# Computing the last batch's feature projections during the routing phase and keeping them in spent SBUF buffers

A Trainium2 kernel in raw Bass, reviewed for correctness before it was run.

## The reference

~~~python
import numpy as np
import jax
import jax.numpy as jnp
def _softmax(x, axis=-1):
    return jax.nn.softmax(x, axis=axis)
def _gelu(x):
    return jax.nn.gelu(x, approximate=True)
def _silu(x):
    return jax.nn.silu(x)
def _sigmoid(x):
    return jax.nn.sigmoid(x)
def _layernorm(x, axis=-1, eps=1e-05):
    m = jnp.mean(x, axis=axis, keepdims=True)
    v = jnp.var(x, axis=axis, keepdims=True)
    return (x - m) / jnp.sqrt(v + eps)
def _scatter_add(tgt, idx, src, axis=0):
    return tgt.at[idx].add(src)
def _segment_sum(src, seg, n):
    return jax.ops.segment_sum(src, seg, n)
kernel_name = 'mk_prb_d1_jaxref_r8_edb984'
def setup_inputs(seed: int=0):
    np.random.seed(seed)
    _w = jnp.asarray
    def _L0_attn_setup():
        import jax, jax.numpy as jnp
        import numpy as np
        DIM = 128
        NUM_HEADS = 16
        HEAD_DIM = DIM // NUM_HEADS
        NB_FEATURES = 32
        def _kernel_feature_map(x, proj):
            z = jnp.einsum('bhtd,hdf->bhtf', x, proj)
            return jnp.exp(z - jnp.max(z, axis=-1, keepdims=True))
        key = jax.random.key(seed)
        k1, k2, k3, k4, k5 = jax.random.split(key, 5)
        x = jax.random.normal(k1, (4, 512, DIM), dtype=jnp.float32)
        w_qkv = jax.random.normal(k2, (DIM, 3 * DIM), dtype=jnp.float32) / np.sqrt(DIM)
        w_out = jax.random.normal(k3, (DIM, DIM), dtype=jnp.float32) / np.sqrt(DIM)
        b_out = jnp.zeros((DIM,), dtype=jnp.float32)
        proj = 0.05 * jax.random.normal(k4, (NUM_HEADS, HEAD_DIM, NB_FEATURES), dtype=jnp.float32)
        return {'x': x, 'w_qkv': w_qkv, 'w_out': w_out, 'b_out': b_out, 'proj': proj}
    _L0_attn_in = _L0_attn_setup()
    def _L0_ffn_setup():
        import jax, jax.numpy as jnp
        import numpy as np
        B, T, D, E, FF, K = (4, 128, 128, 8, 256, 2)
        SINKHORN_ITERS = 3
        def _sinkhorn(log_alpha, iters=SINKHORN_ITERS):
            for _ in range(iters):
                log_alpha = log_alpha - jax.nn.logsumexp(log_alpha, axis=-1, keepdims=True)
                log_alpha = log_alpha - jax.nn.logsumexp(log_alpha, axis=-2, keepdims=True)
            gates = jnp.exp(log_alpha)
            return gates / (jnp.sum(gates, axis=-1, keepdims=True) + 1e-08)
        key = jax.random.key(seed)
        ks = jax.random.split(key, 7)
        scale = 0.02
        return {'x': jax.random.normal(ks[0], (B, T, D), dtype=jnp.float32), 'router_w': jax.random.normal(ks[1], (E, D), dtype=jnp.float32) * scale, 'router_b': jnp.zeros((E,), dtype=jnp.float32), 'temperature': jnp.ones((1,), dtype=jnp.float32) * 0.5, 'wg': jax.random.normal(ks[2], (E, D, FF), dtype=jnp.float32) * scale, 'wp': jax.random.normal(ks[3], (E, D, FF), dtype=jnp.float32) * scale, 'wo': jax.random.normal(ks[4], (E, FF, D), dtype=jnp.float32) * scale}
    _L0_ffn_in = _L0_ffn_setup()
    _d = {'L0_attn_x': _L0_attn_in['x'], 'L0_attn_w_qkv': _L0_attn_in['w_qkv'], 'L0_attn_w_out': _L0_attn_in['w_out'], 'L0_attn_b_out': _L0_attn_in['b_out'], 'L0_attn_proj': _L0_attn_in['proj'], 'L0_ffn_router_w': _L0_ffn_in['router_w'], 'L0_ffn_router_b': _L0_ffn_in['router_b'], 'L0_ffn_temperature': _L0_ffn_in['temperature'], 'L0_ffn_wg': _L0_ffn_in['wg'], 'L0_ffn_wp': _L0_ffn_in['wp'], 'L0_ffn_wo': _L0_ffn_in['wo']}
    _x0 = _d['L0_attn_x']
    _d['L0_attn_x'] = jax.random.normal(jax.random.fold_in(jax.random.key(seed), 1), (16, 256, 128), dtype=_x0.dtype)
    del _x0
    return _d
def reference(L0_attn_x, L0_attn_w_qkv, L0_attn_w_out, L0_attn_b_out, L0_attn_proj, L0_ffn_router_w, L0_ffn_router_b, L0_ffn_temperature, L0_ffn_wg, L0_ffn_wp, L0_ffn_wo):
    def _L0_attn_ref(x, w_qkv, w_out, b_out, proj):
        import jax, jax.numpy as jnp
        import numpy as np
        DIM = 128
        NUM_HEADS = 16
        HEAD_DIM = DIM // NUM_HEADS
        NB_FEATURES = 32
        def _kernel_feature_map(x, proj):
            z = jnp.einsum('bhtd,hdf->bhtf', x, proj)
            return jnp.exp(z - jnp.max(z, axis=-1, keepdims=True))
        B, T, _ = x.shape
        qkv = x @ w_qkv
        q, k, v = jnp.split(qkv, 3, axis=-1)
        def to_heads(t):
            return t.reshape(B, T, NUM_HEADS, HEAD_DIM).transpose(0, 2, 1, 3)
        q, k, v = (to_heads(q), to_heads(k), to_heads(v))
        q_prime = _kernel_feature_map(q, proj)
        k_prime = _kernel_feature_map(k, proj)
        kv = jnp.einsum('bhtf,bhtd->bhfd', k_prime, v)
        k_sum = jnp.sum(k_prime, axis=2)
        z = 1.0 / (jnp.einsum('bhtf,bhf->bht', q_prime, k_sum) + 1e-06)
        out = jnp.einsum('bhtf,bhfd,bht->bhtd', q_prime, kv, z)
        out = out.transpose(0, 2, 1, 3).reshape(B, T, DIM)
        return out @ w_out + b_out
    def _L0_ffn_ref(x, router_w, router_b, temperature, wg, wp, wo):
        import jax, jax.numpy as jnp
        import numpy as np
        B, T, D, E, FF, K = (4, 128, 128, 8, 256, 2)
        SINKHORN_ITERS = 3
        def _sinkhorn(log_alpha, iters=SINKHORN_ITERS):
            for _ in range(iters):
                log_alpha = log_alpha - jax.nn.logsumexp(log_alpha, axis=-1, keepdims=True)
                log_alpha = log_alpha - jax.nn.logsumexp(log_alpha, axis=-2, keepdims=True)
            gates = jnp.exp(log_alpha)
            return gates / (jnp.sum(gates, axis=-1, keepdims=True) + 1e-08)
        temp = jnp.maximum(temperature, 0.1)
        scores = (jnp.einsum('btd,ed->bte', x, router_w) + router_b) / temp
        gates = _sinkhorn(scores)
        topk_vals, topk_idx = jax.lax.top_k(gates, K)
        topk_gates = topk_vals / (jnp.sum(topk_vals, axis=-1, keepdims=True) + 1e-08)
        g = jax.nn.relu(jnp.einsum('btd,edf->btef', x, wg))
        p = jnp.einsum('btd,edf->btef', x, wp)
        all_out = jnp.einsum('btef,efd->bted', g * p, wo)
        gathered = jnp.take_along_axis(all_out, topk_idx[..., None], axis=2)
        expert_out = jnp.sum(gathered * topk_gates[..., None], axis=2)
        return x + expert_out
    x = L0_attn_x
    xn = _layernorm(x, axis=-1)
    x = x + _L0_attn_ref(xn, L0_attn_w_qkv, L0_attn_w_out, L0_attn_b_out, L0_attn_proj) + _L0_ffn_ref(xn, L0_ffn_router_w, L0_ffn_router_b, L0_ffn_temperature, L0_ffn_wg, L0_ffn_wp, L0_ffn_wo)
    return x
_drawn_inputs = setup_inputs
def setup_inputs(seed=0):
    import zlib
    import numpy as np
    out = dict(_drawn_inputs(seed))
    spreads = {'L0_attn_b_out': (0.0, 0.465), 'L0_ffn_router_b': (0.0, 0.8)}
    factors = {'L0_attn_proj': 64.0,
     'L0_ffn_router_w': 8.0,
     'L0_ffn_wg': 8.0,
     'L0_ffn_wp': 8.0,
     'L0_ffn_wo': 8.0,
     'L0_attn_w_qkv': 4.113,
     'L0_attn_w_out': 4.08}
    for name, (base, spread) in spreads.items():
        noise = np.random.default_rng([zlib.crc32(name.encode()), seed]).standard_normal(out[name].shape)
        drawn = base * np.exp(spread * noise) if base else spread * noise
        out[name] = jnp.asarray(drawn.astype(out[name].dtype))
    for name, factor in factors.items():
        out[name] = (out[name] * factor).astype(out[name].dtype)
    return out
~~~

## The kernel before

This version passed the check below.

Parts that the change does not touch are left out, as marked.

~~~python
from contextlib import ExitStack
import concourse.bass as bass
from concourse import mybir
F32 = mybir.dt.float32
F32R = mybir.dt.float32r
I32 = mybir.dt.int32
ALU = mybir.AluOpType
ACT = mybir.ActivationFunctionType
AX_X = mybir.AxisListType.X
P = 128
LN_EPS = 1e-5
DEN_EPS = 1e-6
GATE_EPS = 1e-8
SQRT_TABLE = "sqrt_and_others"
EXP_LN_TABLE = "natural_log_exp_and_others"
def build_program(nc, x, wqT, wkT, wv, w_out, b_out, proj, router_wT, router_b, temperature, w_expert, out):
    D = wv.shape[0]
    NT = x.shape[1] // D
    NB = NT // 2
    HEADS, F = 16, proj.shape[1]
    HD = D // HEADS
    E = router_wT.shape[1]
    FF = w_expert.shape[2] // 3
    FC = FF // P
    FEAT = HEADS * F
    CH = FEAT // P
    HC = HEADS // CH
    VC = HC * HD
    AUG = VC + HC
    TOPK = 2
    ST = 256
    SLOT_TILES = (NT * P * TOPK - E) // ST + E
    FULL = (NT * P * TOPK // P - E) // 2
    HALVES = (NT * P * TOPK + E * (P - 1)) // P - 2 * FULL
    UNITS = FULL + HALVES
    RETURNS = 2 * FULL + HALVES
    LOOP = 6
    GROUP = 4
    NG = NT // GROUP
    BY_ACT = 2
    EARLY = 13
    FLIGHT = 4
    SETTLED = 24
    YR = 16
    POOL_GROUPS = (1, 4)
    UP = 3
    CONSTS = 14
    DX = D + 16
    SPARE = SLOT_TILES * ST
    ROWS = SPARE + ST
    TOKENS = NT * P
    slots_x = nc.dram_tensor("slots_x", [ROWS, DX], F32, kind="Internal").ap()
    units = nc.dram_tensor("units", [UNITS, 2], I32, kind="Internal").ap()
    rows_y = nc.dram_tensor("rows_y", [SLOT_TILES * ST + TOPK * TOKENS, D], F32, kind="Internal").ap()
    with ExitStack() as ctx:
        def sb(name, shape, dt=F32):
            return ctx.enter_context(nc.sbuf_tensor(name, shape, dt))
        def sem(name):
            return ctx.enter_context(nc.semaphore(name))
# ... lines 60 to 88 left out
        shift = sb("shift", [P, NT])
        neg_max = [sb(f"neg_max{n}", [P, HEADS]) for n in range(4)]
        z_sb = [sb(f"z_sb{n}", [P, FEAT]) for n in range(4)]
        feat = [[sb(f"feat{i}_{n}", [P, FEAT]) for n in range(4)] for i in range(2)]
        kv_sb = [sb(f"kv_sb{i}", [P, CH, AUG]) for i in range(2)]
        qT_sb = [sb(f"qT_sb{h}", [P, CH * P]) for h in range(2)]
        den = sb("den", [P, 2 * CH, HC])
        inv_den = sb("inv_den", [P, 2 * CH, HC])
        att = sb("att", [P, 2 * P])
        attT = sb("attT", [P, 2 * P])
        W = NT * E
        scores = sb("scores", [P, W])
        row_max, row_sum, row_ln = (sb(n, [P, NT]) for n in ("row_max", "row_sum", "row_ln"))
        row_shift, row_exp, row_log = (sb(n, [P, W]) for n in ("row_shift", "row_exp", "row_log"))
        col_negmax, col_sum, col_share = (sb(n, [P, 1]) for n in ("col_negmax", "col_sum", "col_share"))
        col_exp, col_scaled = (sb(n, [P, 2 * P]) for n in ("col_exp", "col_scaled"))
        col_inv, row_inv = col_exp[:, 0:P], row_ln
        gate_exp = sb("gate_exp", [P, W])
        gate_sum, gate_inv, best_rank = (sb(n, [P, NT]) for n in ("gate_sum", "gate_inv", "best_rank"))
        top = [sb(f"top{k}", [P, NT]) for k in range(TOPK)]
        chosen = [sb(f"chosen{k}", [P, W]) for k in range(TOPK)]
        ranked = sb("ranked", [P, W])
        mask = sb("mask", [P, W], F32R)
        top_sum, top_inv = sb("top_sum", [P, NT]), sb("top_inv", [P, NT])
        second_weight = sb("second_weight", [P, NT])
        prefix, start = (sb(n, [P, E, NT]) for n in ("prefix", "start"))
        position, picked = sb("position", [P, W]), [sb(f"picked{k}", [P, W]) for k in range(TOPK)]
        padded_i, whole_i = sb("padded_i", [P, E], I32), sb("whole_i", [P, E], I32)
        end_slot, first_slot = (sb(n, [P, E]) for n in ("end_slot", "first_slot"))
# ... lines 118 to 138 left out
        bank = [ctx.enter_context(nc.psum_tensor(f"bank{i}", [P, 512], F32)) for i in range(8)]
        V_BANK, Z_BANK, QT_BANK, KV_BANK, ROUTE_BANK = 0, 1, 5, 6, 7
        XT_BANK, UP_BANK, Y_BANK = 0, 2, 6
        ND = CH * AUG
        x_landed = [sem(f"x_landed{g}") for g in range(NG)]
        feature_weights_landed, weights_landed, zeros_landed = (
            sem(n) for n in ("feature_weights_landed", "weights_landed", "zeros_landed"))
        zeros_set, consts_set, ident_set, chunk_mask_set = (
            sem(n) for n in ("zeros_set", "consts_set", "ident_set", "chunk_mask_set"))
        head_set, proj_landed = sem("head_set"), sem("proj_landed")
        stats_done, moments_done, std_done, rstd_done, shift_done = (
            sem(n) for n in ("stats_done", "moments_done", "std_done", "rstd_done", "shift_done"))
        xn_by_pool, xn_by_act = sem("xn_by_pool"), sem("xn_by_act")
        xnT_ready, xnT_copied, scores_ready, base_added = (
            sem(n) for n in ("xnT_ready", "xnT_copied", "scores_ready", "base_added"))
        diag_ready, w_feat_ready, w_feat_copied = sem("diag_ready"), sem("w_feat_ready"), sem("w_feat_copied")
        w_feat_split, xnT_rounded, xnT_split = sem("w_feat_split"), sem("xnT_rounded"), sem("xnT_split")
        z_ready, z_negmax, z_shifted, feat_ready = (
            sem(n) for n in ("z_ready", "z_negmax", "z_shifted", "feat_ready"))
        v_ready, v_copied, ones_set, kv_ready, kv_masked = (
            sem(n) for n in ("v_ready", "v_copied", "ones_set", "kv_ready", "kv_masked"))
        qT_ready, qT_copied, nd_ready, den_step, att_ready = (
            sem(n) for n in ("qT_ready", "qT_copied", "nd_ready", "den_step", "att_ready"))
        attT_ready, attT_copied, proj_ready, acc_added = (
            sem(n) for n in ("attT_ready", "attT_copied", "proj_ready", "acc_added"))
        route_step = sem("route_step")
# ... lines 165 to 188 left out
        N_FEATURE_WEIGHTS, N_WEIGHTS = 3, 5
# ... lines 190 to 193 left out
        def by_expert(t):
            return t[:, :].rearrange("p (e i) -> p i e", e=E)
        def wide(t, n):
            return t[:, :].unsqueeze(2).broadcast_to([P, t.shape[1], n])
        def over_tiles(t, n):
# ... lines 199 to 207 left out
        def v_bank(g):
            return bank[(KV_BANK, V_BANK)[g % 2]]
        def qT_bank(h):
            return (QT_BANK, ROUTE_BANK)[h]
        def by_half(t):
            return t.rearrange("p (h c) -> p h c", h=2)
        def late(v, n):
            return not isinstance(v, int) or v >= n
        def attend_early(step):
            for b in range(EARLY):
                step(b, b // 2, b % 2, tail=b > 0)
        def tile_split_in(b):
            k = b - (EARLY - 1 - UP)
            return k if 0 <= k < UP else None
        def attend_late(step):
            for b in range(EARLY, NB + 1):
                step(b, b // 2, b % 2, front=b + 1 < NB, back=b < NB)
        def ahead(n, q, r):
            return LOOP * q + r + n, q + (r + n) // LOOP, (r + n) % LOOP
        def kv_bank(b):
            return bank[Z_BANK if isinstance(b, int) and b == NB - 1 else KV_BANK]
        def nd(b):
            return kv_bank(b)[:, ND:ND + 2 * CH * AUG].rearrange("p (c a) -> p c a", a=AUG)
        def xT_bank(r):
            return bank[XT_BANK + r % 2][:, 0:ST]
        def up_bank(half, r):
            return bank[UP_BANK + 2 * half + r % 2]
        def y_bank(r, t):
            return bank[Y_BANK + r % 2][:, t * D:(t + 1) * D]
        def y_tile(r, t):
            return xn[:, 2 * (r % YR) + t, 0:D]
        def y_plane(k, g):
            whole = (xn, w_tile)[k][:, :, :].rearrange("p j d -> p (j d)")
            return whole[:, g * GROUP * D:(g + 1) * GROUP * D]
        def in_token_order(t, col):
            return t[:, :, col].rearrange("p (n two) -> p two n", two=2)
        def in_routing_order(t):
            return t[:, :].rearrange("p (two n) -> p two n", two=2)
        DVE_GROUPS = tuple(g for g in range(NG) if g not in POOL_GROUPS)
# ... lines 247 to 276 left out
        def _(sp):
            for g in range(NG):
                cols = slice(g * GROUP * D, (g + 1) * GROUP * D)
                sp.dma_start(acc[:, g * GROUP:(g + 1) * GROUP, :].rearrange("p j d -> p (j d)"),
                             x[:, cols]).then_inc(x_landed[g], 16)
            for dst, src in ((wv_sb[:, :], wv), (w_out_sb[:, :], w_out), (b_out_sb[:, :], b_out.broadcast_to([P, D])),
                             (router_b_sb[:, :], router_b.broadcast_to([P, E])),
# ... lines 284 to 286 left out
            ZR = ROWS // P
# ... lines 288 to 338 left out
            for n, g in enumerate(POOL_GROUPS):
                store_group(sp, g, added_by_pool, n)
            sp.wait_ge(out_stored, 16 * (NG + 1))
        @block.gpsimd
        def _(pool):
            def row_after(k, first, end):
                pool.iota(xn[:, first:end, D], pattern=[[1, end - first]], base=SPARE + k * TOKENS + first,
                          channel_multiplier=NT, allow_small_or_imprecise_dtypes=True).then_inc(meta_set, 1)
            def second_choice(first, end, part):
                for i in range(FLIGHT):
# ... lines 349 to 366 left out
            pool.memset(earlier[:, :], 1.0).then_inc(zeros_set, 1)
            pool.memset(scan_keep[:, :, :], 1.0).then_inc(zeros_set, 1)
            pool.wait_ge(zeros_set, 5)
            pool.affine_select(out=ident[:, :], in_=ident[:, :], compare_op=ALU.not_equal, fill=1.0, base=0,
# ... lines 371 to 377 left out
            pool.iota(spare_row[:, :], pattern=[[P, RETURNS]], base=0, channel_multiplier=1,
                      allow_small_or_imprecise_dtypes=True).then_inc(consts_set, 1)
            pool.memset(scan_keep[:, :, 0:1], 0.0).then_inc(consts_set, 1)
            pool.iota(rank_of_expert[:, :], pattern=[[-1, E]], base=E, channel_multiplier=0,
                      allow_small_or_imprecise_dtypes=True).then_inc(consts_set, 1)
            pool.iota(unit_lines[:, 0:1], pattern=[[0, 1]], base=0, channel_multiplier=ST,
                      allow_small_or_imprecise_dtypes=True).then_inc(consts_set, 1)
            pool.iota(unit_lines[:, 1:2], pattern=[[0, 1]], base=FULL * P, channel_multiplier=P,
                      allow_small_or_imprecise_dtypes=True).then_inc(consts_set, 1)
            pool.memset(shift_of_part[:, 2 * E:2 * E + 1], float(2 * ROWS)).then_inc(consts_set, 1)
            pool.memset(expert_step_of_part[:, :], 1.0).then_inc(consts_set, 1)
# ... lines 389 to 398 left out
            for g in range(NG):
                cols = slice(g * GROUP * P, (g + 1) * GROUP * P)
                pool.wait_ge(xnT_copied, g + 1)
                pool.tensor_copy(by_token_tile(xnT_high[:, cols]), xnT_group(g)).then_inc(xnT_rounded, 1)
                pool.wait_ge(xnT_rounded, g + 1)
                pool.tensor_tensor(by_token_tile(xnT_low[:, cols]), xnT_group(g), by_token_tile(xnT_high[:, cols].bitcast(F32)),
                                   ALU.subtract)\
                    .then_inc(xnT_split, 1)
            def set_ones(g):
                pool.wait_ge(v_ready, g + 1)
                pool.wait_ge(xnT_split, g + 1)
                pool.memset(v_group(g)[:, :, VC:AUG], 1.0).then_inc(ones_set, 1)
            def half_tile(n):
                return n // 2, slice(n % 2 * D // 2, (n % 2 + 1) * D // 2)
            def add_xn(n):
                j, cols = half_tile(n)
                pool.tensor_tensor(acc[:, j, cols], acc[:, j, cols], xn[:, j, cols], ALU.add).then_inc(base_added, 1)
            def add_bias(n):
                j, cols = half_tile((n + 4 * (EARLY - 1)) % (2 * NT))
                pool.tensor_tensor(acc[:, j, cols], acc[:, j, cols], b_out_sb[:, cols], ALU.add).then_inc(bias_added, 1)
            pool.wait_ge(weights_landed, 16 * N_WEIGHTS)
            pool.wait_ge(xn_by_pool, NG)
            pool.wait_ge(xn_by_act, NG)
            for g in range(NG - 2):
                set_ones(g)
            pool.wait_ge(gates_ready, 1)
            parts = by_tile(gate_exp)
            for n in range(3):
# ... lines 427 to 429 left out
                to = to[:, :].rearrange("p (i e) -> p i e", e=half)
                pool.tensor_tensor(to, parts[:, :, 0:half], parts[:, :, half:2 * half], ALU.add).then_inc(gates_summed, 1)
                parts = to
            pool.wait_ge(gates_summed, 3)
# ... lines 434 to 450 left out
            for k in range(TOPK):
                pool.wait_ge(slots_ready, k + 1)
                for j in range(NT):
                    i = routing_tile(j)
                    n = k * NT + j
                    if k == 1 and j == 0:
                        second_choice(0, SETTLED, 0)
                    if k == 1 and j == SETTLED:
                        second_choice(SETTLED, NT, 1)
                    if n >= FLIGHT:
                        pool.wait_ge(scattered[n % FLIGHT], 16 * (n // FLIGHT))
                    add_xn(n)
                    pool.indirect_dma_start(slots_x, bass.IndirectOffsetOnAxis(slot_i[k][:, i:i + 1], 0),
                                            xn[:, j, :], None).then_inc(scattered[n % FLIGHT], 16)
            spent = [t[:, :] for t in (scores, row_shift, row_exp, row_log, col_exp, col_scaled, gate_exp, ranked, position,
                                       *picked, *chosen)] + [scan_keep[:, :, :].rearrange("p e i -> p (e i)")]
            def fill_gap(n):
                if n < 2 * NT:
                    add_bias(n)
                else:
                    pool.tensor_tensor(spent[n - 2 * NT][:, 0:D // 2], b_out_sb[:, 0:D // 2], b_out_sb[:, D // 2:D], ALU.add)
            def send_rows(k):
                pool.wait_ge(rows_numbered, k + 1)
                pool.wait_ge(y_scaled, k + 1)
                for t in range(halves(k)):
# ... lines 476 to 489 left out
        def _(pe):
            def feature_weights():
                pe.wait_ge(feature_weights_landed, 16 * N_FEATURE_WEIGHTS)
                pe.wait_ge(diag_ready, 1)
                diag = proj_diag[:, :, :].rearrange("p h f -> p (h f)")
                pe.matmul(bank[2][:, :], wkT_sb[:, :], diag, start=True, stop=True).then_inc(w_feat_ready, 1)
                pe.matmul(bank[3][:, :], wqT_sb[:, :], diag, start=True, stop=True).then_inc(w_feat_ready, 1)
            def keep_warm(n, free_bank):
                for _ in range(n):
                    pe.matmul(bank[free_bank][:, 0:P], ones[:, :], ones[:, :], start=True, stop=True)
# ... lines 500 to 515 left out
            pe.wait_ge(consts_set, 2)
            keep_warm(20, 4)
            feature_weights()
            pe.wait_ge(ident_set, 1)
            for g in range(NG):
                keep_warm(2, 4)
                transposes(g)
                if g >= 1:
                    router(g - 1)
            def xT(t, f, half):
                return t[:, (2 * f + half) * P:(2 * f + half + 1) * P]
            def z(n, f):
                if n == 0:
                    pe.wait_ge(xnT_split, f // 2 + 1)
                if late(f, 1):
                    pe.wait_ge(z_shifted, 4 * f + n - 3)
                to, half, qk = bank[Z_BANK + n][:, :], n % 2, n // 2
                pe.matmul(to, xT(xnT_high, f, half), w_feat_high[:, qk, :], start=True, stop=False)
                pe.matmul(to, xT(xnT_high, f, half), w_feat_low[:, qk, :], start=False, stop=False)
                pe.matmul(to, xT(xnT_low, f, half), w_feat_high[:, qk, :], start=False, stop=True).then_inc(z_ready, 1)
            def values(g):
                if g == 0:
                    pe.wait_ge(weights_landed, 16 * N_WEIGHTS)
                if g >= 2:
                    pe.wait_ge(v_copied, g - 1)
                for t in range(GROUP):
                    mm = pe.matmul(v_bank(g)[:, t * P:(t + 1) * P], xnT(g * GROUP + t), wv_sb[:, :], start=True, stop=True)
                mm.then_inc(v_ready, 1)
            def kv(b, par):
                pe.wait_ge(feat_ready, 4 * b + 2)
                pe.wait_ge(v_copied, NG - 1 if b == 0 else NG)
                pe.wait_ge(ones_set, b // 2 + 1)
                if isinstance(b, int) and b == NB - 1:
                    pe.wait_ge(z_shifted, 4 * b + 1)
                elif late(b, 1):
                    pe.wait_ge(att_ready, b)
                if isinstance(b, int) and b == EARLY:
                    pe.wait_ge(y_scaled, UNITS)
                for c in range(CH):
# ... lines 555 to 557 left out
                mm.then_inc(kv_ready, 1)
            def qT(h, b, par):
                pe.wait_ge(feat_ready, 4 * b + 3 + h)
                if h == 1:
                    pe.wait_ge(positions_set, 1)
                    if late(b, 1):
                        pe.wait_ge(qT_copied, 2 * b)
                elif late(b, 2):
                    pe.wait_ge(acc_added, b - 1)
                for c in range(CH):
                    mm = pe.transpose(bank[qT_bank(h)][:, c * P:(c + 1) * P],
                                      feat[par][2 + h][:, c * P:(c + 1) * P], ident[:, :])
                mm.then_inc(qT_ready, 1)
            def numden(b, par):
                pe.wait_ge(qT_copied, 2 * b + 2)
                pe.wait_ge(kv_masked, b + 1)
                for h in range(2):
                    for c in range(CH):
                        at = ND + (h * CH + c) * AUG
                        mm = pe.matmul(kv_bank(b)[:, at:at + AUG], qT_sb[h][:, c * P:(c + 1) * P],
                                       kv_sb[par][:, c, :], start=True, stop=True)
                mm.then_inc(nd_ready, 1)
            def attention_T(b):
                pe.wait_ge(att_ready, b + 1)
                for h in range(2):
                    mm = pe.transpose(bank[V_BANK][:, (2 + h) * P:(3 + h) * P], att[:, h * P:(h + 1) * P],
                                      ident[:, :])
                mm.then_inc(attT_ready, 1)
            def project(b, last):
                pe.wait_ge(attT_copied, b + 1)
                pe.wait_ge(acc_added, NB - 1) if last else pe.wait_ge(qT_copied, 2 * b + 3)
                for h in range(2):
                    mm = pe.matmul(bank[QT_BANK][:, h * P:(h + 1) * P], attT[:, h * P:(h + 1) * P],
                                   w_out_sb[:, :], start=True, stop=True)
                mm.then_inc(proj_ready, 1)
            def rows_to_columns():
                pe.wait_ge(row_normed, 1)
                for h in range(2):
                    mm = pe.transpose(bank[ROUTE_BANK][:, h * P:(h + 1) * P], row_log[:, h * P:(h + 1) * P], ident[:, :])
                mm.then_inc(cols_in, 1)
            def columns_to_rows():
# ... lines 599 to 609 left out
            def counts():
                pe.wait_ge(mask_ready, 1)
                pe.matmul(bank[ROUTE_BANK][:, 0:W], earlier_r[:, :], mask[:, :], start=True, stop=True)
                pe.matmul(bank[ROUTE_BANK][:, W:2 * W], ones_r[:, :], mask[:, :], start=True, stop=True)\
                    .then_inc(counts_ready, 1)
            def route():
                router(NG - 1)
                pe.wait_ge(w_feat_split, 2)
                z(0, 0)
# ... lines 619 to 622 left out
                z(2, 0)
                values(2)
                columns_to_rows()
                z(3, 0)
                values(3)
                column_totals(1)
                values(4)
                values(5)
                column_totals(2)
                values(6)
                values(7)
            def step(b, b_half, par, front=True, back=True, tail=True):
                f = b + 1
                if front:
                    z(0, f)
                    z(1, f)
                if back:
                    kv(b, par)
                if not front and back:
                    qT(0, b, par)
                    qT(1, b, par)
                    keep_warm(6, Z_BANK + 1)
                    attention_T(b - 1)
                    numden(b, par)
                    project(b - 1, last=False)
                    keep_warm(6, Z_BANK + 1)
                    return
                if tail:
                    attention_T(b - 1)
                if back:
                    qT(0, b, par)
                whole = isinstance(b, int) and b == 0
                if whole:
                    pe.wait_ge(v_copied, NG)
                    keep_warm(9, V_BANK)
                    counts()
                if front:
                    z(2, f)
                if whole:
                    z(3, f)
                    keep_warm(8, V_BANK)
                if back:
                    qT(1, b, par)
                if isinstance(b, int) and b == 1:
                    pe.wait_ge(z_shifted, 4 * f)
                    keep_warm(6, Z_BANK + 3)
                if front and not whole:
                    z(3, f)
                if tail:
                    project(b - 1, last=not back)
                if back:
                    numden(b, par)
            route()
            attend_early(step)
            def rows_T(k, q, r):
                pe.wait_ge(rows_landed[r], 16 * (q + 1))
                if late(k, 2):
                    pe.wait_ge(xT_low_ready, k - 1)
                for t in range(halves(k)):
                    mm = pe.transpose(xT_bank(r)[:, t * P:(t + 1) * P], x_tile[r][:, t, 0:D], ident[:, :])
                mm.then_inc(xT_ready, 1)
            def up(k, q, r):
# ... lines 685 to 687 left out
                if late(k, 2):
                    pe.wait_ge(hidden_ready, k - 1)
                for half in range(2):
                    for c in range(FC):
                        cols = slice(half * FF + c * P, half * FF + (c + 1) * P)
                        rows = slice(0, halves(k) * P)
                        to = up_bank(half, r)[:, c * ST:c * ST + halves(k) * P]
                        pe.matmul(to, w_high[n][:, cols], xT_high[n][:, rows], start=True, stop=False)
                        pe.matmul(to, w_high[n][:, cols], xT_low[n][:, rows], start=False, stop=False)
# ... lines 697 to 731 left out
        def _(act):
# ... lines 733 to 748 left out
            def copy_xnT(g):
                act.wait_ge(xnT_ready, g + 1)
                act.copy(xnT_group(g), by_token_tile(bank[g % 2][:, :])).then_inc(xnT_copied, 1)
            for g in range(NG + 2):
                if g < NG:
                    root(g)
                if 1 <= g <= NG:
                    normalise(g - 1)
                if g >= 2:
                    copy_xnT(g - 2)
            act.preload_act_table_set(EXP_LN_TABLE)
            def features(n, f, par):
                act.wait_ge(z_shifted, 4 * f + n + 1)
                if late(f, 2):
                    if n < 2:
                        act.wait_ge(kv_ready, f - 1)
                    else:
                        act.wait_ge(qT_ready, 2 * f - 4 + n - 1)
                act.activation(feat[par][n][:, :], z_sb[n][:, :], ACT.Exp).then_inc(feat_ready, 1)
            def copy_values(g):
                act.wait_ge(v_ready, g + 1)
                act.wait_ge(xnT_split, g + 1)
                act.copy(v_group(g)[:, :, 0:VC], v_bank(g)[:, :].rearrange("p (b v) -> p b v", v=VC)).then_inc(v_copied, 1)
            def copy_qT(h, b):
                act.wait_ge(qT_ready, 2 * b + h + 1)
                if late(b, 1):
                    act.wait_ge(nd_ready, b)
                act.copy(qT_sb[h][:, :], bank[qT_bank(h)][:, :]).then_inc(qT_copied, 1)
            def copy_attT(b):
                act.wait_ge(attT_ready, b + 1)
                if late(b, 1):
                    act.wait_ge(proj_ready, b)
                act.copy(attT[:, :], bank[V_BANK][:, 2 * P:4 * P]).then_inc(attT_copied, 1)
            def route():
                act.wait_ge(row_shifted, 1)
                act.activation(row_exp[:, :], row_shift[:, :], ACT.Exp).then_inc(row_exped, 1)
                act.wait_ge(row_summed, 1)
                act.activation(row_ln[:, :], row_sum[:, :], ACT.Ln).then_inc(row_lned, 1)
                features(0, 0, 0)
                copy_values(0)
                act.wait_ge(col_maxed, 1)
                act.activation(col_exp[:, :], bank[ROUTE_BANK][:, 0:W], ACT.Exp, bias=col_negmax[:, :],
                               accum_out=col_sum[:, :]).then_inc(col_summed, 1)
                features(1, 0, 0)
                for g in range(1, 4):
                    copy_values(g)
                features(2, 0, 0)
                for g in range(4, NG):
                    copy_values(g)
                features(3, 0, 0)
            def step(b, b_half, par, front=True, back=True, tail=True):
                f, f_par = b + 1, 1 - par
                if tile_split_in(b) is not None:
                    weights_high(tile_split_in(b), 0, tile_split_in(b))
                whole = isinstance(b, int) and b == 0
                both = whole or back and not front
                if both:
                    copy_qT(0, b)
                    copy_qT(1, b)
                if front:
                    features(0, f, f_par)
                    features(1, f, f_par)
                if back and not both:
                    copy_qT(0, b)
                if tail:
                    copy_attT(b - 1)
                if back and not both:
                    copy_qT(1, b)
                if front:
                    features(2, f, f_par)
                    features(3, f, f_par)
            def rows_high(k, q, r):
                act.wait_ge(xT_ready, k + 1)
                if late(k, UP):
                    act.wait_ge(up_ready, 2 * (k - UP + 1))
                act.copy(xT_high[r % UP][:, 0:halves(k) * P], xT_bank(r)[:, 0:halves(k) * P]).then_inc(xT_high_ready, 1)
            def weights_high(k, q, r):
                act.wait_ge(w_landed[r], 16 * (q + 1))
                act.copy(w_high[r % UP][:, :], w_tile[:, r, 0:2 * FF]).then_inc(w_high_ready, 1)
            def relu(k, q, r):
                act.wait_ge(up_ready, 2 * k + 1)
# ... lines 830 to 864 left out
            for b in range(NB - 2, NB):
                act.wait_ge(added_by_dve, TOPK * (len(DVE_GROUPS) - 1) + 1 + b - (NB - 2) + 1)
                act.dma_start(out[:, 2 * b * D:2 * (b + 1) * D], acc[:, 2 * b:2 * b + 2, :].rearrange("p j d -> p (j d)"))\
                    .then_inc(out_stored, 16)
        @block.vector
        def _(dve):
# ... lines 871 to 893 left out
            dve.wait_ge(head_set, 3)
            dve.tensor_tensor(proj_diag[:, :, :], over_tiles(proj_sb, HEADS), wide(head_of_row, F), ALU.mult)\
                .then_inc(diag_ready, 1)
            for g in range(NG + 1):
                if g < NG:
                    statistics(g)
                if g >= 1:
                    scale_and_shift(g - 1)
            for n in range(2):
                dve.wait_ge(w_feat_ready, n + 1)
                dve.tensor_copy(w_feat_high[:, n, :], bank[2 + n][:, :]).then_inc(w_feat_copied, 1)
            for n in range(2):
                dve.wait_ge(w_feat_copied, n + 1)
                dve.tensor_tensor(w_feat_low[:, n, :], bank[2 + n][:, :], w_feat_high[:, n, :].bitcast(F32),
                                  ALU.subtract).then_inc(w_feat_split, 1)
            def args(n):
                return bank[Z_BANK + n][:, :].rearrange("p (h f) -> p h f", f=F)
            def z_max(n, f):
                dve.wait_ge(z_ready, 4 * f + n + 1)
                dve.tensor_reduce(neg_max[n][:, :], args(n), AX_X, ALU.max, negate=True).then_inc(z_negmax, 1)
            def z_shift(n, f):
                dve.wait_ge(z_negmax, 4 * f + n + 1)
                if late(f, 1):
                    dve.wait_ge(feat_ready, 4 * f + n - 3)
                dve.tensor_tensor(z_sb[n][:, :].rearrange("p (h f) -> p h f", f=F), args(n), wide(neg_max[n], F),
                                  ALU.add).then_inc(z_shifted, 1)
            def mask_kv(b, par):
                dve.wait_ge(kv_ready, b + 1)
                if late(b, 2):
                    dve.wait_ge(nd_ready, b - 1)
                dve.tensor_tensor(kv_sb[par][:, :, :], kv_bank(b)[:, 0:CH * AUG].rearrange("p (c a) -> p c a", c=CH),
                                  over_tiles(chunk_mask, CH), ALU.mult).then_inc(kv_masked, 1)
            def denominators(b):
                dve.wait_ge(nd_ready, b + 1)
# ... lines 928 to 952 left out
            def choose(k, values):
# ... lines 954 to 957 left out
                settle(dve.tensor_tensor(by_tile(chosen[k]), by_tile(ranked), wide(best_rank, E), ALU.is_equal))
            def row_shares(src, to, n):
                settle(dve.tensor_reduce(row_sum[:, :], src, AX_X, ALU.add))
                settle(dve.reciprocal(row_inv[:, :], row_sum[:, :]))
                dve.tensor_tensor(by_tile(to), src, wide(row_inv, E), ALU.mult).then_inc(rows_scaled, 1)
            def column_shares(to, n):
                dve.wait_ge(cols_totalled, n)
                dve.wait_ge(rows_scaled, n)
                settle(dve.reciprocal(col_inv, bank[ROUTE_BANK][:, (n - 1) * P:n * P]))
                return dve.tensor_tensor(by_half(to[:, :]), by_half(row_exp[:, :]), col_inv.unsqueeze(1).broadcast_to([P, 2, P]), ALU.mult)
            def route():
                dve.wait_ge(scores_ready, NG)
                settle(dve.scalar_tensor_tensor(
                    by_tile(scores), bank[ROUTE_BANK][:, 0:W].rearrange("p (i e) -> p i e", e=E),
# ... lines 972 to 976 left out
                dve.wait_ge(row_exped, 1)
                dve.tensor_reduce(row_sum[:, :], by_tile(row_exp), AX_X, ALU.add).then_inc(row_summed, 1)
                z_shift(0, 0)
                dve.wait_ge(row_lned, 1)
# ... lines 981 to 989 left out
                settle(dve.reciprocal(col_share[:, :], col_sum[:, :]))
                dve.tensor_scalar(col_scaled[:, :], col_exp[:, :], col_share[:, :], None, ALU.mult).then_inc(col_normed, 1)
                z_max(2, 0)
                dve.wait_ge(rows_in, 1)
# ... lines 994 to 997 left out
                z_max(3, 0)
                column_shares(gate_exp, 2).then_inc(gates_ready, 1)
                dve.wait_ge(gates_ready, 1)
                choose(0, gate_exp)
                settle(dve.scalar_tensor_tensor(rest[:, :], chosen[0][:, :], -4.0, gate_exp[:, :], ALU.mult, ALU.add))
                choose(1, rest)
                dve.tensor_tensor(by_expert(mask), by_tile(chosen[0]), by_tile(chosen[1]), ALU.add).then_inc(mask_ready, 1)
                z_shift(3, 0)
                invert_gates()
# ... lines 1007 to 1033 left out
            def number_units(part_of_work):
# ... lines 1035 to 1058 left out
                elif part_of_work == 5:
# ... lines 1060 to 1062 left out
                    dve.tensor_copy(unit_i[:, 1:2], unit_expert[:, :]).then_inc(experts_ready, 1)
            def step(b, b_half, par, front=True, back=True, tail=True):
                f = b + 1
                divides = tail and not (isinstance(b, int) and b in (1, EARLY))
# ... lines 1067 to 1157 left out
            add_projection(NB - 1)
            dve.wait_ge(acc_added, NB)
            for n in range(len(DVE_GROUPS) - 1):
                combine_group(n)
            combine(dve, 0, NG - 1, added_by_dve, len(DVE_GROUPS) - 1)
            dve.wait_ge(plane_landed[1][NG - 1], 16)
            dve.wait_ge(added_by_dve, TOPK * (len(DVE_GROUPS) - 1) + 1)
            for h in range(2):
                half = slice(h * GROUP // 2 * D, (h + 1) * GROUP // 2 * D)
                tiles = acc[:, (NG - 1) * GROUP + 2 * h:(NG - 1) * GROUP + 2 * h + 2, :].rearrange("p j d -> p (j d)")
                dve.tensor_tensor(tiles, y_plane(1, NG - 1)[:, half], tiles, ALU.add).then_inc(added_by_dve, 1)
def kernel(L0_attn_x, L0_attn_w_qkv, L0_attn_w_out, L0_attn_b_out, L0_attn_proj, L0_ffn_router_w, L0_ffn_router_b,
           L0_ffn_temperature, L0_ffn_wg, L0_ffn_wp, L0_ffn_wo):
# ... lines 1171 to 1174 left out
    B, T, D = x.shape
    NT = B * T // P
    w_qkv = np.asarray(L0_attn_w_qkv)
    wg, wp, wo = (np.asarray(a) for a in (L0_ffn_wg, L0_ffn_wp, L0_ffn_wo))
    E, _, FF = wg.shape
# ... lines 1180 to 1195 left out
    args = [nc.dram_tensor(n, a.shape, mybir.dt.from_np(a.dtype), kind="ExternalInput").ap() for n, a in arrays.items()]
    out = nc.dram_tensor("out_dram", (P, NT * D), F32, kind="ExternalOutput").ap()
# ... lines 1198 to 1202 left out
~~~

## The change

The feature-map arguments of the last batch (f = 15) are multiplied early, partly in gaps where the tensor engine only kept itself warm. The scalar engine copies them to SBUF, into `proj_diag` and three pairs of routing buffers that are no longer needed. The final attention steps then read these copies, so PE skips `z(n, 15)` near the end and the vector engine need not wait for it. Filler matmuls are redistributed, and Pool's scratch list drops the six buffers that now hold live data.

~~~diff
--- before.py
+++ after.py
@@ -96,13 +96,15 @@
         inv_den = sb("inv_den", [P, 2 * CH, HC])
         att = sb("att", [P, 2 * P])
         attT = sb("attT", [P, 2 * P])
         W = NT * E
-        scores = sb("scores", [P, W])
+        scores_shift, exp_log, cols = (sb(n, [P, 2 * W]) for n in ("scores_shift", "exp_log", "cols"))
+        scores, row_shift = scores_shift[:, 0:W], scores_shift[:, W:2 * W]
+        row_exp, row_log = exp_log[:, 0:W], exp_log[:, W:2 * W]
+        col_exp, col_scaled = cols[:, 0:W], cols[:, W:2 * W]
+        z_kept = [proj_diag[:, :, :].rearrange("p h f -> p (h f)"), scores_shift[:, :], exp_log[:, :], cols[:, :]]
         row_max, row_sum, row_ln = (sb(n, [P, NT]) for n in ("row_max", "row_sum", "row_ln"))
-        row_shift, row_exp, row_log = (sb(n, [P, W]) for n in ("row_shift", "row_exp", "row_log"))
         col_negmax, col_sum, col_share = (sb(n, [P, 1]) for n in ("col_negmax", "col_sum", "col_share"))
-        col_exp, col_scaled = (sb(n, [P, 2 * P]) for n in ("col_exp", "col_scaled"))
         col_inv, row_inv = col_exp[:, 0:P], row_ln
         gate_exp = sb("gate_exp", [P, W])
         gate_sum, gate_inv, best_rank = (sb(n, [P, NT]) for n in ("gate_sum", "gate_inv", "best_rank"))
         top = [sb(f"top{k}", [P, NT]) for k in range(TOPK)]
@@ -151,8 +153,9 @@
         xn_by_pool, xn_by_act = sem("xn_by_pool"), sem("xn_by_act")
         xnT_ready, xnT_copied, scores_ready, base_added = (
             sem(n) for n in ("xnT_ready", "xnT_copied", "scores_ready", "base_added"))
         diag_ready, w_feat_ready, w_feat_copied = sem("diag_ready"), sem("w_feat_ready"), sem("w_feat_copied")
+        kept_z_ready, kept_z_copied = sem("kept_z_ready"), sem("kept_z_copied")
         w_feat_split, xnT_rounded, xnT_split = sem("w_feat_split"), sem("xnT_rounded"), sem("xnT_split")
         z_ready, z_negmax, z_shifted, feat_ready = (
             sem(n) for n in ("z_ready", "z_negmax", "z_shifted", "feat_ready"))
         v_ready, v_copied, ones_set, kv_ready, kv_masked = (
@@ -223,8 +226,12 @@
             for b in range(EARLY, NB + 1):
                 step(b, b // 2, b % 2, front=b + 1 < NB, back=b < NB)
         def ahead(n, q, r):
             return LOOP * q + r + n, q + (r + n) // LOOP, (r + n) % LOOP
+        def kept_z_bank(n):
+            return bank[(QT_BANK, QT_BANK, QT_BANK, V_BANK)[n]]
+        def kept(f):
+            return isinstance(f, int) and f == NB - 1
         def kv_bank(b):
             return bank[Z_BANK if isinstance(b, int) and b == NB - 1 else KV_BANK]
         def nd(b):
             return kv_bank(b)[:, ND:ND + 2 * CH * AUG].rearrange("p (c a) -> p c a", a=AUG)
@@ -461,10 +468,9 @@
                         pool.wait_ge(scattered[n % FLIGHT], 16 * (n // FLIGHT))
                     add_xn(n)
                     pool.indirect_dma_start(slots_x, bass.IndirectOffsetOnAxis(slot_i[k][:, i:i + 1], 0),
                                             xn[:, j, :], None).then_inc(scattered[n % FLIGHT], 16)
-            spent = [t[:, :] for t in (scores, row_shift, row_exp, row_log, col_exp, col_scaled, gate_exp, ranked, position,
-                                       *picked, *chosen)] + [scan_keep[:, :, :].rearrange("p e i -> p (e i)")]
+            spent = [t[:, :] for t in (gate_exp, ranked, position, *picked, *chosen)] + [scan_keep[:, :, :].rearrange("p e i -> p (e i)")]
             def fill_gap(n):
                 if n < 2 * NT:
                     add_bias(n)
                 else:
@@ -532,8 +538,20 @@
                 to, half, qk = bank[Z_BANK + n][:, :], n % 2, n // 2
                 pe.matmul(to, xT(xnT_high, f, half), w_feat_high[:, qk, :], start=True, stop=False)
                 pe.matmul(to, xT(xnT_high, f, half), w_feat_low[:, qk, :], start=False, stop=False)
                 pe.matmul(to, xT(xnT_low, f, half), w_feat_high[:, qk, :], start=False, stop=True).then_inc(z_ready, 1)
+            def keep_z(n):
+                f, half, qk = NB - 1, n % 2, n // 2
+                pe.wait_ge(xnT_split, NG)
+                if n == 1:
+                    pe.wait_ge(kept_z_copied, 1)
+                if n == 2:
+                    pe.wait_ge(kept_z_copied, 2)
+                    pe.wait_ge(qT_copied, 1)
+                to = kept_z_bank(n)[:, :]
+                pe.matmul(to, xT(xnT_high, f, half), w_feat_high[:, qk, :], start=True, stop=False)
+                pe.matmul(to, xT(xnT_high, f, half), w_feat_low[:, qk, :], start=False, stop=False)
+                pe.matmul(to, xT(xnT_low, f, half), w_feat_high[:, qk, :], start=False, stop=True).then_inc(kept_z_ready, 1)
             def values(g):
                 if g == 0:
                     pe.wait_ge(weights_landed, 16 * N_WEIGHTS)
                 if g >= 2:
@@ -563,8 +581,10 @@
                     if late(b, 1):
                         pe.wait_ge(qT_copied, 2 * b)
                 elif late(b, 2):
                     pe.wait_ge(acc_added, b - 1)
+                else:
+                    pe.wait_ge(kept_z_copied, (2, 4)[b])
                 for c in range(CH):
                     mm = pe.transpose(bank[qT_bank(h)][:, c * P:(c + 1) * P],
                                       feat[par][2 + h][:, c * P:(c + 1) * P], ident[:, :])
                 mm.then_inc(qT_ready, 1)
@@ -578,8 +598,10 @@
                                        kv_sb[par][:, c, :], start=True, stop=True)
                 mm.then_inc(nd_ready, 1)
             def attention_T(b):
                 pe.wait_ge(att_ready, b + 1)
+                if isinstance(b, int) and b == 0:
+                    pe.wait_ge(kept_z_copied, 4)
                 for h in range(2):
                     mm = pe.transpose(bank[V_BANK][:, (2 + h) * P:(3 + h) * P], att[:, h * P:(h + 1) * P],
                                       ident[:, :])
                 mm.then_inc(attT_ready, 1)
@@ -628,21 +650,24 @@
                 column_totals(1)
                 values(4)
                 values(5)
                 column_totals(2)
+                keep_z(0)
                 values(6)
                 values(7)
+                keep_z(1)
             def step(b, b_half, par, front=True, back=True, tail=True):
                 f = b + 1
-                if front:
+                multiplied = front and not kept(f)
+                if multiplied:
                     z(0, f)
                     z(1, f)
                 if back:
                     kv(b, par)
                 if not front and back:
                     qT(0, b, par)
+                    keep_warm(3, Z_BANK + 2)
                     qT(1, b, par)
-                    keep_warm(6, Z_BANK + 1)
                     attention_T(b - 1)
                     numden(b, par)
                     project(b - 1, last=False)
                     keep_warm(6, Z_BANK + 1)
@@ -653,26 +678,32 @@
                     qT(0, b, par)
                 whole = isinstance(b, int) and b == 0
                 if whole:
                     pe.wait_ge(v_copied, NG)
-                    keep_warm(9, V_BANK)
+                    keep_warm(3, V_BANK)
                     counts()
-                if front:
+                if multiplied:
                     z(2, f)
                 if whole:
                     z(3, f)
-                    keep_warm(8, V_BANK)
+                    keep_z(2)
+                    keep_z(3)
                 if back:
                     qT(1, b, par)
                 if isinstance(b, int) and b == 1:
                     pe.wait_ge(z_shifted, 4 * f)
                     keep_warm(6, Z_BANK + 3)
-                if front and not whole:
+                if multiplied and not whole:
                     z(3, f)
                 if tail:
                     project(b - 1, last=not back)
+                if whole:
+                    pe.wait_ge(kept_z_copied, 3)
+                    keep_warm(3, QT_BANK)
                 if back:
                     numden(b, par)
+                if isinstance(f, int) and f == NB - 1:
+                    keep_warm(3, Z_BANK + 2)
             route()
             attend_early(step)
             def rows_T(k, q, r):
                 pe.wait_ge(rows_landed[r], 16 * (q + 1))
@@ -768,8 +799,11 @@
             def copy_values(g):
                 act.wait_ge(v_ready, g + 1)
                 act.wait_ge(xnT_split, g + 1)
                 act.copy(v_group(g)[:, :, 0:VC], v_bank(g)[:, :].rearrange("p (b v) -> p b v", v=VC)).then_inc(v_copied, 1)
+            def copy_kept_z(n):
+                act.wait_ge(kept_z_ready, n + 1)
+                act.copy(z_kept[n], kept_z_bank(n)[:, :]).then_inc(kept_z_copied, 1)
             def copy_qT(h, b):
                 act.wait_ge(qT_ready, 2 * b + h + 1)
                 if late(b, 1):
                     act.wait_ge(nd_ready, b)
@@ -792,10 +826,14 @@
                 features(1, 0, 0)
                 for g in range(1, 4):
                     copy_values(g)
                 features(2, 0, 0)
-                for g in range(4, NG):
+                for g in range(4, NG - 2):
                     copy_values(g)
+                copy_kept_z(0)
+                for g in range(NG - 2, NG):
+                    copy_values(g)
+                copy_kept_z(1)
                 features(3, 0, 0)
             def step(b, b_half, par, front=True, back=True, tail=True):
                 f, f_par = b + 1, 1 - par
                 if tile_split_in(b) is not None:
@@ -803,8 +841,11 @@
                 whole = isinstance(b, int) and b == 0
                 both = whole or back and not front
                 if both:
                     copy_qT(0, b)
+                    if whole:
+                        copy_kept_z(2)
+                        copy_kept_z(3)
                     copy_qT(1, b)
                 if front:
                     features(0, f, f_par)
                     features(1, f, f_par)
@@ -905,18 +946,21 @@
             for n in range(2):
                 dve.wait_ge(w_feat_copied, n + 1)
                 dve.tensor_tensor(w_feat_low[:, n, :], bank[2 + n][:, :], w_feat_high[:, n, :].bitcast(F32),
                                   ALU.subtract).then_inc(w_feat_split, 1)
-            def args(n):
-                return bank[Z_BANK + n][:, :].rearrange("p (h f) -> p h f", f=F)
+            def args(n, f):
+                return (z_kept[n] if kept(f) else bank[Z_BANK + n][:, :]).rearrange("p (h f) -> p h f", f=F)
             def z_max(n, f):
-                dve.wait_ge(z_ready, 4 * f + n + 1)
-                dve.tensor_reduce(neg_max[n][:, :], args(n), AX_X, ALU.max, negate=True).then_inc(z_negmax, 1)
+                if kept(f):
+                    dve.wait_ge(kept_z_copied, 4)
+                else:
+                    dve.wait_ge(z_ready, 4 * f + n + 1)
+                dve.tensor_reduce(neg_max[n][:, :], args(n, f), AX_X, ALU.max, negate=True).then_inc(z_negmax, 1)
             def z_shift(n, f):
                 dve.wait_ge(z_negmax, 4 * f + n + 1)
                 if late(f, 1):
                     dve.wait_ge(feat_ready, 4 * f + n - 3)
-                dve.tensor_tensor(z_sb[n][:, :].rearrange("p (h f) -> p h f", f=F), args(n), wide(neg_max[n], F),
+                dve.tensor_tensor(z_sb[n][:, :].rearrange("p (h f) -> p h f", f=F), args(n, f), wide(neg_max[n], F),
                                   ALU.add).then_inc(z_shifted, 1)
             def mask_kv(b, par):
                 dve.wait_ge(kv_ready, b + 1)
                 if late(b, 2):
~~~

## The check

The check is the build for the chip, then a run in the instruction-level simulator with its race detector on. The run must end, and the outputs must be finite and agree with the reference within bounds. The ways it can end:

A. it passes
B. a data race: two accesses to the same memory (SBUF, PSUM or DRAM) that nothing orders, a PSUM bank conflict among them
C. a semaphore race: a wait that different increments can meet, or an increment or clear that is not ordered with a wait and can change what the wait sees
D. deadlock or hang: instructions wait on each other for ever, whether the build finds the cycle, the simulator stops, or the run times out
E. NaN or inf turns up in an output or on the way
F. wrong values: finite, but they differ from the reference by more than the check allows
G. a read of memory that was never written or still holds another tile's data, or an access out of bounds
H. the build refuses the kernel: no space, an operand or instruction that the hardware rules do not allow, or a check of the builder such as low-precision accumulation
I. the chip stops the program with an error

## The review, before the run

The sizes are NT = 32, NB = 16, NG = 8, W = 256 and FEAT = 512. Each `z_kept` entry is therefore exactly [128, 512]. A full PSUM bank also holds 512 fp32 values.

**Banks of the early products.** `keep_z(0..2)` use bank 5 and `keep_z(3)` uses bank 0.
- Nothing visible uses bank 5 before `keep_z(0)`. `keep_z(1)` waits for `kept_z_copied` 1.
- `qT(0, 0)` takes the new `else` and waits for `(2, 4)[0]` = 2.
- `keep_z(2)` waits for `kept_z_copied` 2 and `qT_copied` 1. The filler on `QT_BANK` waits for 3, and `qT(0, 1)` waits for 4.
- `keep_z(3)` follows PE's own `pe.wait_ge(v_copied, NG)`, so `copy_values(7)` has left bank 0. The next write there, `attention_T(0)`, waits for `kept_z_copied` 4.

The page "PSUM — Partial Sum Buffer" of the Trainium skill makes concurrent engine access to one bank and quadrant an error. Every handover here is covered.

**Progress.**
- On ACT the route order is `copy_values(4, 5)`, kept 0, `copy_values(6, 7)`, kept 1, `features(3)`.
- PE's `values(6)` and `values(7)` need `v_copied` 5 and 6, both reached before kept 0.
- In step 0, ACT does `copy_qT(0)`, kept 2, kept 3, `copy_qT(1)`. PE does `qT(0)`, `keep_z(2)`, `keep_z(3)`, `qT(1)`. The orders agree.
- Pool reaches `xnT_split` 8 before its `set_ones` waits, so that wait closes no cycle.

**Counts.** `z_ready` now ends at 60, and `z_max` waits for at most 4·14 + 3 + 1 = 60. `z_negmax`, `z_shifted` and `feat_ready` still reach 64. Both kept semaphores reach 4, each from one engine in order.

**Storage taken over.**
- `proj_diag`: its PE readers precede `keep_z(0)` in PE order, and ACT waits for that matmul's increment.
- `scores_shift`: the row pass ends before `col_maxed`, which ACT awaits. `keep_z(1)` also follows `column_totals(2)`.
- `exp_log` and `cols`: `column_shares(gate_exp, 2)` reads `row_exp` and `col_inv`. It finishes before `z_shift(3, 0)`, and `features(3, 0, 0)` waits for `z_shifted` 4 before kept 2 and 3 are copied.

**Waits that disappeared with `z(n, 15)`.**
- The new filler on bank 3 in step 14 has no wait of its own. `qT(1, 14)` has already waited for `feat_ready` 60, which implies `z_shifted` 60, so the vector reads of bank 3 are done.
- In step 15, `kv(15)` still waits for `z_shifted` 61 before it uses bank 1.
- `z_max(n, 15)` overwrites `neg_max[n]` without the old path through PE. The earlier reader, `z_shift(n, 14)`, is on the same in-order engine. Later own-engine waits on `z_negmax` separate the two.
- `z_shift(n, 15)` still guards `z_sb` with `feat_ready`.

**Pool scratch.** FULL = 28 and HALVES = 15, so RETURNS = 71. One `fill_gap` per return gives 71 − 64 = 7 extra fillers, and the new list has 8 entries. The buffers now written (`ranked`, `position`, `picked`, `chosen`) are routing data. By then Pool has waited for both `slots_ready` values, `rows_numbered` and `y_scaled`.

**Layouts and numerics.** The slices remain contiguous in the free dimension and the helpers only slice and rearrange. The high/low triple matmul is the same, followed by what should be an fp32 copy. The vector add now reads two SBUF tensors, both starting at partition 0, which avoids the quadrant hazard in "VectorE: DVE Perf Modes" of the Trainium skill. The new outer name `cols` is shadowed only by locals.

**Least trusted place.** This is the early overwrite of `scores_shift` by `copy_kept_z(1)`. It can run while the vector engine is still in `choose(...)`. The declaration of `rest` and the targets of Pool's gate sums are not shown. If either aliased `scores` or `row_shift`, this would be a race. Nothing visible says so, and the author copies the still-live pairs later on purpose.

Chances: A 80%, B 10%, C 1%, D 3%, E 1%, F 2%, G 1%, H 2%, I 0%.

Forecast: A

## The result

The version passed the check. It also gave the right result on a Trainium2 chip.

## Which parts matter

Each of these was run through the same check:

- the change without its part at lines 807 to 918 (from `copy_qT(1, b)`) of the kernel before: deadlocked ("DeadlockException: Deadlock detected! / simulate(): machine quiescent with 23 timeline(s) still parked — deadlock: /   core 0 I-108: parked on SemWait { wait: SyncWait { sync_type: semaphore, id: 175, ant_name: Some("experts_ready"), wait_mode: sem_ge_imm, wait_value: Some(2), wait_reg: None }, receive_overhead_ns: 0 }")

## Why

The version holds because each early product has a one-way handover from PE to ACT to the vector engine, and, as far as the printed lines show, each reused bank or buffer has a wait or an in-order engine behind it.

**Bank 5, used three times.** `keep_z(0)`, `keep_z(1)` and `keep_z(2)` all write `QT_BANK`. `keep_z(1)` waits for `kept_z_copied` 1. `qT(0, 0)` waits for `(2, 4)[0]` = 2. `keep_z(2)` waits for `kept_z_copied` 2 and `qT_copied` 1, so ACT has taken both the kept copy and the transposed queries. `qT(0, 1)` waits for 4. Without the `else` wait, `qT(0, 0)` could overwrite kept product 1 before ACT read it (not run).

**Bank 0.** `keep_z(3)` follows `pe.wait_ge(v_copied, NG)`, so the last value copy has left the bank. `attention_T(0)`, which writes columns 256 to 511, waits for `kept_z_copied` 4. The old `keep_warm(8, V_BANK)` is gone. Left after `keep_z(3)`, it could have overwritten the first 128 columns of the product before ACT read them (not run).

**The count of four.** ACT supplies two increments in `route` and two in step 0, between `copy_qT(0, b)` and `copy_qT(1, b)`. The part-left-out run bears on this place. It drops `copy_kept_z(2)`, `copy_kept_z(3)` and the vector-engine changes to `args`, `z_max` and `z_shift`.

In PE's step 0 the code order is then `qT(0)`, `keep_z(2)`, `keep_z(3)`, `qT(1)`, `pe.wait_ge(kept_z_copied, 3)`, `numden(0)`. On ACT the only increments left are the two in `route`, so the count stops at 2. PE passes `keep_z(2)`, which needs 2, and parks at the wait for 3. `numden(0)` never issues and `nd_ready` stays at 0. The tool reports "machine quiescent with 23 timeline(s) still parked" and names a wait on `experts_ready`. The printed increment of that semaphore is in the vector engine's `number_units`, so the named wait fits a consequence further down the line.

**The vector engine's source.** `z_ready` gets 4 increments for each of f = 0 to 14, so it ends at 60. Unchanged, `z_max(0, 15)` would wait for 61 for ever. The new branch waits for `kept_z_copied` 4 and reads `z_kept[n]`. The removed part held both halves, so this second stall is counted from the code and not run by itself.

**Storage.** `proj_diag` is last read by PE matmuls that precede `keep_z(0)`. `exp_log` and `cols` are overwritten after `features(3, 0, 0)`, which waits for `z_shifted` 4. That lies behind the vector engine's last printed use of `row_exp` and `col_inv`. Pool's `spent` list drops the six buffers. Leaving them in could let a filler write the first 64 columns of a buffer that holds kept data (not run). With one `fill_gap` per return (the calls are not printed), RETURNS = 71 and 64 bias additions leave seven fillers, which fit eight entries.

**What stays open.** The early overwrite of `scores_shift` by `copy_kept_z(1)` depends partly on lines not printed, such as the declaration of `rest`. The full pass with the race detector found no conflict there, but no run isolates it. That PE parks at the wait for 3, and the chain from there to `experts_ready`, are inferred from the code.

## On a chip

The version also gave the right result on a Trainium2 chip, so correctness has more behind it than the simulator pass. Speed stays open: by the Trainium skill's page "TensorE: Matmul & The Clock Gate" the array's clock follows recent activity, and this change redistributes the filler matmuls, but no timing is shown.

## The review in hindsight

The forecast was right. The deciding step was to follow both engines through step 0 ("In step 0, ACT does `copy_qT(0)`, kept 2, kept 3, `copy_qT(1)`") and to check that "Both kept semaphores reach 4, each from one engine in order." The part-left-out run bears this out: without those ACT copies and the vector-engine branch, the kernel deadlocks. The count of `z_ready` at 60 was also the right check, because the old wait would have asked for 61.

One gap is real but harmless. The review closed the new filler on bank 3 in step 14 and did not mention the one added in step 15 between `qT(0, b, par)` and `qT(1, b, par)`. It closes the same way: `qT(0, 15)` has waited for `feat_ready` 63, and bank 3 receives no product for f = 15, so its last vector-engine read is already over.

The least trusted place, the early overwrite of `scores_shift`, caused no failure. It was sensibly left at a small chance, since the printed lines alone could not close it.

## What to carry to other kernels

When a product is moved earlier and parked in other storage, recount every semaphore its old path raised. A consumer left on an old count that is no longer reached waits for ever, and so does a producer waiting for a copy that is missing. For each bank used again, list the writes in the producer's order and find the wait that proves the previous reader is done. Take buffers that become live again off every scratch list. A deadlock report may name a wait far from the first one that stalled, so look for the missing increment in code order.
